# A change to a kernel

A Trainium2 kernel in raw Bass. Each change is traced through the code before it is run; then its result is given, and at the end why.

## The inputs

From the reference program:

~~~python
kernel_name = 'mk_xattn_ffn_d1_seqx_r8_0a059a'
~~~

The reference program's inputs, by name, type and shape:

~~~text
x: float32 [4, 256, 256]
ctx_1024: float32 [4, 256, 128]
L0_xattn_in_proj_w: float32 [256, 128]
L0_xattn_conv_w: float32 [256, 4]
L0_xattn_conv_b: float32 [256]
L0_xattn_x_proj_w: float32 [40, 256]
L0_xattn_dt_proj_w: float32 [256, 8]
L0_xattn_dt_proj_b: float32 [256]
L0_xattn_A_log: float32 [256, 16]
L0_xattn_D: float32 [256]
L0_ffn_Wg: float32 [256, 8]
L0_ffn_w1: float32 [8, 256, 1024]
L0_ffn_w2: float32 [8, 1024, 256]
~~~

## The kernel

This version passes the check below. Parts that the changes do not touch are left out, as marked.

~~~python
from contextlib import ExitStack
import numpy as np
import concourse.bass as bass
from concourse import mybir
F32 = mybir.dt.float32
F32R = mybir.dt.float32r
BF16 = mybir.dt.bfloat16
U32 = mybir.dt.uint32
ALU = mybir.AluOpType
ACT = mybir.ActivationFunctionType
AX = mybir.AxisListType
P = 128
B, L, DM = 4, 256, 256
DC = 128
DI, DS, TAPS, DR = 256, 16, 4, 8
EC = DI // P
T = B * L
TILES = T // P
BT = L // P
NE, TOPK, DFF = 8, 2, 1024
CAP = (5 * T * TOPK // NE + 3) // 4
SLOTS = NE * CAP
ET = (CAP + P - 1) // P
EROWS = [min(P, CAP - t * P) for t in range(ET)]
FC = DFF // P
KC = DM // P
ROW = DM + 2
DROPPED = 8192.0
EPS = 1e-5
CB, DSK, CONVW, ALOG = 0, 1, 2, 2 + TAPS
DTB = ALOG + DS
NCH = DTB + 1
CID, CTRI, CDST = 0, P, 2 * P
CIOTA = CDST + TILES
CBASE = CIOTA + NE
CEND = CBASE + BT * NE
NCONST = CEND + BT * NE
BC = 2 * DS
XPC = 2 * BC
WP = 4
FP = FC // WP
PAIRS = DS // 2
STEPS = B * PAIRS
DRING = 4
CASTS = 2
HRING = 3
SUMS = 2
SLOTS_DA = 2
W1_LATER = 4
EXP_SET = "natural_log_exp_and_others"
YBANK, CBANK, BBANK, WBANK, DABANK = 0, 1, 2, 3, 4
V0BANK = DABANK + 2
XBANK = [CBANK] + [BBANK] * (B - 1)
TOPAT, PLACEAT, PICKAT, SLOTAT = 2 * BT * NE, 4 * BT * NE, 6 * BT * NE, 10 * BT * NE
FAR = 8192.0
HALVED = (0, 1, 3, 9, 17) + tuple(PAIRS * b + p for b in range(1, B) for p in (0, 5)) + (28, 30, 31)
def halves(g):
    return sum(1 for n in HALVED if n <= g)
def c_bank(g):
    return WBANK if g == STEPS - 1 else CBANK
def cols(b):
    return slice(b * L, (b + 1) * L)
def tiles_range(b):
    return range(b * BT, (b + 1) * BT)
def tiles_of(b):
    return slice(b * BT, (b + 1) * BT)
def build(nc, x, ctx_t, inproj_t, xproj_t, dt_small, conv_w, chan, wg, w1, w2, consts, slot_numbers, sel,
          out):
    xe_dram = nc.dram_tensor("expert_rows", [SLOTS, ROW], F32, kind="Internal").ap()
    b_dram = nc.dram_tensor("b_rows", [B, DS, L], F32, kind="Internal").ap()
    with ExitStack() as ctx:
        def alloc(stack, name, shape, dt=F32):
            return stack.enter_context(nc.sbuf_tensor(name, shape, dt))
        def sb(name, shape, dt=F32):
            return alloc(ctx, name, shape, dt)
# ... lines 76 to 121 left out
        def sm(name, shape, dt=F32):
            return alloc(scan_mem, name, shape, dt)
# ... lines 124 to 158 left out
        ps = ctx.enter_context(nc.psum_tensor("ps", [P, 8, 2 * L], F32))
        y = ps[:, YBANK, :].rearrange("p (t e) -> p t e", e=DI)
        def by_chunk(bank):
            return ps[:, bank, :].rearrange("p (c t) -> p c t", c=EC)
        def places(b):
            bank = DABANK if b == B - 1 else BBANK
            return ps[:, bank, 0:BT * NE].rearrange("p (t e) -> p t e", e=NE)
        def decays(r):
            return ps[:, DABANK + 2 * r:DABANK + 2 * r + 2, :]
        s = {n: ctx.enter_context(nc.semaphore(n)) for n in (
# ... lines 169 to 191 left out
            def spread_b(b):
                sp.wait_ge(s["brow_done"], b + 1)
                sp.dma_start(b_dram[b], brow[0:DS, :]).then_inc(s["brow_out"], 16)
                sp.wait_ge(s["brow_out"], 16 * (b + 1))
                if b >= 2:
                    sp.wait_ge(s["dbu_done"], PAIRS * (b - 1) - 1)
                for name, n0, n1 in (("b_lo_in", 0 if b else 2 * CASTS, PAIRS), ("b_hi_in", PAIRS, DS)):
                    sp.dma_start(bsb[b % 2][:, n0:n1, :], b_dram[b:b + 1, n0:n1, :].to_broadcast([P, n1 - n0, L])
                                 ).then_inc(s[name], 16)
            def x1_to_out(b):
                sp.wait_ge(s["x1_done"], b + 1)
                sp.dma_start(out[cols(b)].rearrange("(t p) d -> p t d", p=P), x1[:, tiles_of(b), :]
                             ).then_inc(s["x1_out"], 16)
# ... lines 205 to 218 left out
            def rows_in(e):
                sp.dma_start(xe[:, 0:2, :], xe_dram[e * CAP:e * CAP + 2 * P].rearrange("(t p) r -> p t r", p=P)).then_inc(s["xe_in"], 16)
                sp.dma_start(xe[0:EROWS[2], 2, :], xe_dram[e * CAP + 2 * P:(e + 1) * CAP]).then_inc(s["xe_in"], 16)
# ... lines 222 to 224 left out
            def w1_load(e):
                sp.wait_ge(s["w1hi_done"], WP * e)
                sp.wait_ge(s["w1lo_done"], WP * e)
                sp.dma_start(w1raw[:], w1[e]).then_inc(s["w1_in"], 16)
# ... lines 229 to 256 left out
            def z_rstd(n, tiles):
                pool.wait_ge(s["z_stats"], n)
                nc.gpsimd.tensor_scalar(vz[:, tiles], mvz[:, tiles, 1], EPS, None, ALU.add).then_inc(s["z_var"], 1)
                pool.wait_ge(s["z_var"], n)
                nc.gpsimd.tensor_tensor(rz[:, tiles], vz[:, tiles], nhalf[:, tiles], ALU.pow
                                        ).then_inc(s["z_rstd"], 1)
                pool.wait_ge(s["z_rstd"], n)
                nc.gpsimd.tensor_tensor(pmz[:, tiles], mvz[:, tiles, 0], rz[:, tiles], ALU.mult
                                        ).then_inc(s["z_mean"], 1)
                pool.wait_ge(s["z_mean"], n)
                nc.gpsimd.tensor_scalar(nmz[:, tiles], pmz[:, tiles], -1.0, None, ALU.mult
                                        ).then_inc(s["z_scale"], 1)
# ... lines 269 to 292 left out
            def softplus_d(b):
                pool.wait_ge(s["sp_exp"], b + 1)
                nc.gpsimd.tensor_scalar(spd, spe, 1.0, -1.0, ALU.add, ALU.add).then_inc(s["sp_d"], 1)
            def softplus_w(b):
                pool.wait_ge(s["sp_t"], b + 1)
                pool.wait_ge(s["sp_d"], b + 1)
                nc.gpsimd.tensor_tensor(spt, spt, spd, ALU.subtract).then_inc(s["sp_w"], 1)
            def softplus_delta(b):
                pool.wait_ge(s["sp_ln"], b + 1)
                pool.wait_ge(s["sp_w"], b + 1)
                nc.gpsimd.tensor_tensor(delta[:, :, cols(b)], spl, spt, ALU.add).then_inc(s["delta_done"], EC)
            def delta_u(b):
                pool.wait_ge(s["delta_done"], EC * (b + 1))
                nc.gpsimd.tensor_tensor(du[:, :, cols(b)], delta[:, :, cols(b)], u[:, :, cols(b)], ALU.mult
                                        ).then_inc(s["du_done"], 1)
            def add_x(b):
                pool.wait_ge(s["gate_done"], b + 1)
                nc.gpsimd.tensor_tensor(x1[:, tiles_of(b), :], x1[:, tiles_of(b), :], xnat[:, tiles_of(b), :], ALU.add
                                        ).then_inc(s["x1_done"], 1)
            def row_rstd(b):
                pool.wait_ge(s["ln_var"], b + 1)
                nc.gpsimd.tensor_scalar(vx[:, tiles_of(b)], mvx[:, tiles_of(b), 1], EPS, None, ALU.add
                                        ).then_inc(s["ln_eps"], 1)
                pool.wait_ge(s["ln_eps"], b + 1)
                nc.gpsimd.tensor_tensor(rx[:, tiles_of(b)], vx[:, tiles_of(b)], nhalf[:, tiles_of(b)], ALU.pow
                                        ).then_inc(s["ln_rstd"], 1)
            def send(j):
                b = j // BT
                pool.wait_ge(s["gates_done"], b + 1)
                pool.wait_ge(s["slots_done"], b + 1)
                pool.wait_ge(s["xn_done"], j + 1)
                for k in range(TOPK):
                    nc.gpsimd.indirect_dma_start(
                        xe_dram, bass.IndirectOffsetOnAxis(ap=sloti[:, j, k:k + 1], axis=0),
                        xrow[:, j, k, :], None, bounds_check=SLOTS - 1, oob_is_err=False
                    ).then_inc(s["scattered0"], 16)
# ... lines 329 to 391 left out
            def low_w2(e, m):
                fs = slice(m * FP, (m + 1) * FP)
                pool.wait_ge(s["w2hi_done"], WP * e + m + 1)
                nc.gpsimd.tensor_tensor(w2lo[:, fs, :], w2raw[:, fs, :], w2hi[:, fs, :].bitcast(F32),
                                        ALU.subtract).then_inc(s["w2lo_done"], 1)
            def fetch(e):
                pool.wait_ge(s["meta_done"], 2 * (e + 1 if e else 2))
                if e >= 1:
                    pool.wait_ge(s["res_out"], 16 * ET * e)
                for t in range(ET):
                    nc.gpsimd.indirect_dma_start(
                        so_far[0:EROWS[t], t, :], None, out,
                        bass.IndirectOffsetOnAxis(ap=dst[0:EROWS[t], e * ET + t, :], axis=0),
                        bounds_check=T - 1, oob_is_err=False).then_inc(s[f"so_far_in{t}"], 16)
            def send_results(e):
                for t in range(ET):
                    pool.wait_ge(s["r_done"], ET * e + t + 1)
                    nc.gpsimd.indirect_dma_start(
                        out, bass.IndirectOffsetOnAxis(ap=dst[0:EROWS[t], e * ET + t, :], axis=0),
                        eo[0:EROWS[t], t, :], None, bounds_check=T - 1, oob_is_err=False
                    ).then_inc(s["res_out"], 16)
# ... lines 413 to 436 left out
            def z_silu(tiles, scaled):
                act.wait_ge(s["z_scale"], scaled)
                for j in tiles:
                    ins = nc.scalar.activation(zs[:, j, :], xnat[:, j, :], ACT.Silu,
                                               bias=nmz[:, j:j + 1], scale=rz[:, j:j + 1])
                ins.then_inc(s["zs_done"], 1)
            def u_silu(b, bank):
                act.wait_ge(s["conv_psum"], b)
                for c in range(EC):
                    nc.scalar.activation(u[:, c, cols(b)], by_chunk(bank)[:, c, :], ACT.Silu,
                                         bias=ch[:, c, CB:CB + 1]).then_inc(s["u_done"], 1)
            def hi_rows(b):
                nc.scalar.activation(stack[:, cols(b)], ps[0:XPC, XBANK[b], 0:L], ACT.Copy).then_inc(s["hi_done"], 1)
            def b_rows(b):
                act.wait_ge(s["xp_psum"], b + 1)
                if b:
                    act.wait_ge(s["brow_out"], 16 * b)
                nc.scalar.activation(brow[0:DS, :], ps[0:DS, XBANK[b], 0:L], ACT.Copy).then_inc(s["brow_done"], 1)
            def decay_exps(b, bank):
                act.wait_ge(s["v_psum"], b + 1)
                if b:
                    act.wait_ge(s["delta_done"], EC * b)
                    nc.scalar.activation(spe, by_chunk(bank), ACT.Abs).then_inc(s["sp_abs"], 1)
                else:
                    for c in range(EC):
                        nc.scalar.activation(spe[:, c, :], ps[:, bank + c, 0:L], ACT.Abs,
                                             bias=ch[:, c, DTB:DTB + 1]).then_inc(s["sp_abs"], 1)
                act.wait_ge(s["sp_abs"], EC + b)
                nc.scalar.activation(spe, spe, ACT.Exp, scale=-1.0).then_inc(s["sp_exp"], 1)
            def logs(b):
                act.wait_ge(s["sp_exp"], b + 1)
                nc.scalar.activation(spl, spe, ACT.Ln, bias=1.0).then_inc(s["sp_ln"], 1)
            def z_turned(b):
                act.wait_ge(s["zt_psum"], b + 1)
                nc.scalar.activation(zst[:, tiles_of(b), :], ps[:, WBANK, :].rearrange("p (j d) -> p j d", j=BT),
                                     ACT.Copy).then_inc(s["zt_done"], 1)
            def b_copy(j, bank):
                act.wait_ge(s["b_psum"], j + 1)
                nc.scalar.activation(bsb[0][:, 2 * j:2 * j + 2, :], by_chunk(bank), ACT.Copy
                                     ).then_inc(s["b_done"], 1)
# ... lines 477 to 491 left out
            def x1_turned(b):
                act.wait_ge(s["xt_psum"], b + 1)
                if b:
                    act.wait_ge(s["lg_psum"], b)
                nc.scalar.activation(xnt[:], by_chunk(BBANK), ACT.Copy).then_inc(s["xt_done"], 1)
            def normalise(j):
                act.wait_ge(s["ln_scale"], j // BT + 1)
                nc.scalar.activation(xrow[:, j, :, 0:DM],
                                     x1[:, j:j + 1, :].to_broadcast([P, TOPK, DM]), ACT.Identity,
                                     bias=nmx[:, j:j + 1], scale=rx[:, j:j + 1]).then_inc(s["xn_done"], 1)
            def row_scales(b):
                act.wait_ge(s["ln_rstd"], b + 1)
                nc.scalar.activation(nrx[:, tiles_of(b)], rx[:, tiles_of(b)], ACT.Copy, scale=-1.0
                                     ).then_inc(s["ln_neg"], 1)
                act.wait_ge(s["ln_neg"], b + 1)
                for j in range(b * BT, (b + 1) * BT):
                    ins = nc.scalar.activation(nmx[:, j:j + 1], mvx[:, j, 0:1], ACT.Copy, scale=nrx[:, j:j + 1])
                ins.then_inc(s["ln_scale"], 1)
            def top_exp(b):
                if b < B - 1:
                    act.wait_ge(s["oh_done"], b + 1)
                    for j in range(b * BT, (b + 1) * BT):
                        ins = nc.scalar.activation(ntop[:, j:j + 1], top[:, j, 0:1], ACT.Copy, scale=nrx[:, j:j + 1])
                    ins.then_inc(s["top_bias"], 1)
                act.wait_ge(s["top_bias"], b + 1)
                for j in range(b * BT, (b + 1) * BT):
                    ins = nc.scalar.activation(etop[:, j, :], top[:, j, :], ACT.Exp, bias=ntop[:, j:j + 1],
                                               scale=rx[:, j:j + 1])
                ins.then_inc(s["top_exp"], 1)
            def weigh(b):
                act.wait_ge(s["weights_sum"], b + 1)
                act.wait_ge(s["const_done"], 1)
                for j in tiles_range(b):
                    ins = nc.scalar.activation(xrow[:, j, :, DM], etop[:, j, 0:TOPK], ACT.Copy,
                                               scale=rsum[:, j:j + 1])
                ins.then_inc(s["gates_done"], 1)
            def split_w1(e, m):
                fs = slice(m * FP * P, (m + 1) * FP * P)
                act.wait_ge(s["w1_in"], 16 * (e + 1))
                act.wait_ge(s["h_psum"], FC * e)
                nc.scalar.activation(w1hi[:, :, fs], w1raw[:, :, fs], ACT.Copy
                                     ).then_inc(s["w1hi_done"], 1)
            def split_w2(e, m):
                fs = slice(m * FP, (m + 1) * FP)
                act.wait_ge(s["w2_in"], 16 * (e + 1))
                act.wait_ge(s["o_psum"], e)
                nc.scalar.activation(w2hi[:, fs, :], w2raw[:, fs, :], ACT.Copy).then_inc(s["w2hi_done"], 1)
# ... lines 539 to 560 left out
            def skip_rows(b):
                act.wait_ge(s["u_done"], EC * (b + 1))
                if b:
                    act.wait_ge(s["opened"], b)
                for c in range(EC):
                    ins = nc.scalar.activation(skip[:, c, :], u[:, c, cols(b)], ACT.Copy,
                                               scale=ch[:, c, DSK:DSK + 1])
                ins.then_inc(s["skip_done"], 1)
            skip_rows(0)
            def silu_pieces(b, bank, tiles, scaled):
                nc.scalar.preload_act_table(ACT.Silu)
                u_silu(b, bank)
                z_silu(tiles, scaled)
                nc.scalar.preload_act_table_set(EXP_SET)
# ... lines 575 to 624 left out
            def second_row(j):
                nc.scalar.activation(xrow[:, j, 1, 0:DM], x1[:, j, :], ACT.Identity,
                                     bias=nmx[:, j:j + 1], scale=rx[:, j:j + 1]).then_inc(s["xn_done"], 1)
            def rows_hi(e):
                act.wait_ge(s["xet_psum"], e + KC)
                nc.scalar.activation(xthi[:, :, bass.ds(e * CAP, CAP)], ps[:, 6:8, 0:CAP], ACT.Copy
                                     ).then_inc(s["xthi_done"], 1)
            def hidden_hi(e, f):
                act.wait_ge(s["h_psum"], e * FC + f + 1)
                nc.scalar.activation(hthi[:, f, :], ps[:, f % 4, 0:CAP], ACT.Relu).then_inc(s["hthi_done"], 1)
# ... lines 635 to 642 left out
                    rows_hi(e + 1)
                    for m in range(FP if first else 0, WP):
                        split_w1(e + 1, m)
                    act.wait_ge(s["o_psum"], e + 1)
                    nc.scalar.activation(eot[:], ps[:, 4:6, 0:CAP], ACT.Copy).then_inc(s["o_done"], 1)
            for c in range(KC):
                act.wait_ge(s["xet_psum"], c + 1)
                nc.scalar.activation(xthi[:, c, 0:CAP], ps[:, 6 + c, 0:CAP], ACT.Copy
                                     ).then_inc(s["xthi_done"], 1)
            for j in tiles_range(B - 1):
                second_row(j)
            expert(0, True, False)
            with act.Fori(1, NE - 1) as e:
                expert(e, False, False)
            expert(NE - 1, False, True)
        @block.tensor
        def _(pe):
            pe.wait_ge(s["ones_made"], 1)
            def keep_clock(n, bank):
                for _ in range(n):
                    nc.tensor.matmul(ps[:, bank, 0:P], onesf[:], onesf[:], start=True, stop=True)
            def x_proj(b, c, bank):
                return nc.tensor.matmul(ps[0:XPC, bank, 0:L], xps[:, c, :], u[:, c, cols(b)],
                                        start=(c == 0), stop=(c == EC - 1))
            def dt_bias(bank):
                for c in range(EC):
                    for t in range(BT):
                        nc.tensor.matmul(by_chunk(bank)[:, c, t * P:(t + 1) * P], dtb[:, c * P:(c + 1) * P], ident,
                                         start=(c == 0 and t == 0), stop=False, is_transpose=True,
                                         skip_group_check=True)
            def dt_part(b, k, bank):
                for c in range(EC):
                    ins = nc.tensor.matmul(by_chunk(bank)[:, c, :], wdt[:, k, c * P:(c + 1) * P],
                                           u[:, k, cols(b)], start=False, stop=(k == EC - 1),
                                           skip_group_check=True)
                return ins
            def first_dt(k):
                for c in range(EC):
                    ins = nc.tensor.matmul(ps[:, V0BANK + c, 0:L], wdt[:, k, c * P:(c + 1) * P], u[:, k, cols(0)],
                                           start=(k == 0), stop=(k == EC - 1))
                return ins
            def conv(b, c, bank):
                acc = by_chunk(bank)[:, c, :]
                for k in range(TAPS):
                    ins = nc.tensor.matmul(acc[:, k:L], cwb[:, TAPS - 1 - k, c * P:(c + 1) * P],
                                           ctxs[:, b * L:(b + 1) * L - k], start=(c == 0 and k == 0),
                                           stop=(k == TAPS - 1), skip_group_check=True)
                if c == EC - 1:
                    ins.then_inc(s["conv_psum"], 1)
            def z_turn(b):
                for n in range(2 * BT):
                    j, c = 2 * b + n // 2, n % 2
                    ins = nc.tensor.transpose(
                        ps[:, WBANK, n * P:(n + 1) * P],
                        zs[:, 2 * b + c, (j % 2) * P:(j % 2 + 1) * P], ident)
                ins.then_inc(s["zt_psum"], 1)
            def b_cast(j, bank):
                for i in range(2):
                    n = 2 * j + i
                    for c in range(EC):
                        ins = nc.tensor.matmul(ps[:, bank, i * L:(i + 1) * L], xps[:, c, n:n + 1].to_broadcast([P, P]),
                                               u[:, c, cols(0)], start=(i == 0 and c == 0), stop=(c == EC - 1),
                                               skip_group_check=True)
                ins.then_inc(s["b_psum"], 1)
            def c_cast(g):
                b, p = divmod(g, PAIRS)
                pe.wait_ge(s["stack_done"], b + 1)
                if g == STEPS - 1:
                    pe.wait_ge(s["zt_done"], B)
                elif g:
                    pe.wait_ge(s["mult_done"], g)
                for i in range(2):
                    n = DS + 2 * p + i
                    ins = nc.tensor.matmul(ps[:, c_bank(g), i * L:(i + 1) * L], sels[:, n:n + 1].to_broadcast([XPC, P]),
                                           stack[:, cols(b)], start=(i == 0), stop=True, skip_group_check=True)
                ins.then_inc(s["c_psum"], 1)
            def open_sums(b):
                pe.wait_ge(s["skip_done"], b + 1)
                for t in range(BT):
                    for c in range(EC):
                        ins = nc.tensor.matmul(y[:, t, c * P:(c + 1) * P], skip[:, c, t * P:(t + 1) * P], ident,
                                               start=(t == 0 and c == 0), stop=False, is_transpose=True,
                                               skip_group_check=True)
                ins.then_inc(s["opened"], 1)
            def add_state(g):
                for c in range(EC):
                    if g == STEPS - 1 and c == 0:
                        pe.wait_ge(s["mult_half"], 1)
                    else:
                        pe.wait_ge(s["mult_done"], g + 1)
                    for t in range(BT):
                        for i in range(2):
                            ins = nc.tensor.matmul(y[:, t, c * P:(c + 1) * P],
                                                   hc[g % SUMS][:, c, i, t * P:(t + 1) * P], ident, start=False,
                                                   stop=(g % PAIRS == PAIRS - 1), is_transpose=True,
                                                   skip_group_check=True)
                return ins
            def add_zeros(n):
                for i in range(n):
                    nc.tensor.matmul(y[:, i % BT, 0:P], fill[:, 0:P], onesf[:], start=False, stop=False,
                                     skip_group_check=True)
            def turn(rows, first, last):
                for c in range(KC):
                    for t in range(BT):
                        ins = nc.tensor.matmul(
                            ps[:, BBANK, (2 * c + t) * P:(2 * c + t + 1) * P],
                            rows[:, t, c * P:(c + 1) * P], ident, start=(first and c == 0 and t == 0), stop=last,
                            is_transpose=True, skip_group_check=True)
                return ins
            def turn_x1(b):
                pe.wait_ge(s["x1_done"], b + 1)
                turn(x1[:, tiles_of(b), :], True, True).then_inc(s["xt_psum"], 1)
            def logits(b):
                pe.wait_ge(s["wg_done"], 1)
                pe.wait_ge(s["xt_done"], b + 1)
                for t in range(BT):
                    for c in range(KC):
                        ins = nc.tensor.matmul(ps[:, BBANK, t * NE:(t + 1) * NE],
                                               xnt[:, c, t * P:(t + 1) * P], wgs[:, c, :],
                                               start=(t == 0 and c == 0), stop=(c == KC - 1),
                                               skip_group_check=True)
                ins.then_inc(s["lg_psum"], 1)
            def counts_so_far(b):
                before = places(b)
                nc.tensor.matmul(before, onesf[0:1, :], cst[0:1, CBASE:CBASE + BT * NE].rearrange("p (t e) -> p t e", e=NE),
                                 start=True, stop=False, skip_group_check=True)
                for k in range(TOPK):
                    for j in range(b * BT):
                        nc.tensor.matmul(before, ones[:], oh[:, j:j + 1, k, :].to_broadcast([P, BT, NE]),
                                         start=False, stop=False, skip_group_check=True)
            def counts(b):
                pe.wait_ge(s["oh_done"], b + 1)
                before = places(b)
                if b < B - 1:
                    counts_so_far(b)
                for k in range(TOPK):
                    last = nc.tensor.matmul(before, tri[:], oh[:, tiles_of(b), k, :], start=False, stop=False,
                                            skip_group_check=True)
                    for t in range(1, BT):
                        last = nc.tensor.matmul(before[:, t:BT, :], ones[:], oh[:, b * BT:(b + 1) * BT - t, k, :],
                                                start=False, stop=False, skip_group_check=True)
                last.then_inc(s["pos_psum"], 1)
            keep_clock(6, V0BANK)
            pe.wait_ge(s["inp_in"], 16)
            pe.wait_ge(s["ctx_in0"], 16)
            for c, bank in ((0, WBANK), (1, CBANK)):
                nc.tensor.matmul(ps[:, bank, 0:L], inps[:, c * P:(c + 1) * P], ctxs[:, cols(0)],
                                 start=True, stop=True).then_inc(s["xe0_psum"], 1)
            keep_clock(2, BBANK)
            pe.wait_ge(s["dts_in"], 16)
            for k in range(EC):
                ins = nc.tensor.matmul(ps[:, YBANK, k * DI:(k + 1) * DI], dts[:, DI + k * P:DI + (k + 1) * P],
                                       dts[:, 0:DI], start=(k == 0), stop=True, skip_group_check=True)
            ins.then_inc(s["wdt_psum"], 1)
            keep_clock(6, BBANK)
            pe.wait_ge(s["wdt_done"], 1)
            for k in range(EC):
                pe.wait_ge(s["u_done"], k + 1)
                ins = first_dt(k)
            ins.then_inc(s["v_psum"], 1)
            def project(b, bank):
                for c in range(EC):
                    ins = x_proj(b, c, bank)
                ins.then_inc(s["xp_psum"], 1)
            pe.wait_ge(s["xps_in"], 16)
            b_cast(0, BBANK)
            project(0, XBANK[0])
            b_cast(1, WBANK)
            pe.wait_ge(s["ctx_in"], 16)
            pe.wait_ge(s["cw_done"], 1)
            conv(1, 0, YBANK)
            pe.wait_ge(s["sel_done"], 1)
            pe.wait_ge(s["brow_done"], 1)
            c_cast(0)
            conv(1, 1, YBANK)
            pe.wait_ge(s["small_in"], 32)
            pe.wait_ge(s["b_done"], 1)
            for c in range(KC):
                ins = nc.tensor.matmul(ps[:, BBANK, 0:NE], onesf[:], wgs[:, c, :], start=(c == 0),
                                       stop=(c == KC - 1))
            ins.then_inc(s["wg_psum"], 1)
            for g in range(STEPS):
                b, p = divmod(g, PAIRS)
                nb = b + 1
                if b >= 1:
                    if p == (3 if b == B - 1 else 4):
                        logits(b - 1)
                    if p == (4 if b == B - 1 else 6):
                        counts(b - 1)
                if g + 1 < STEPS - 1:
                    c_cast(g + 1)
                if g == STEPS - 3:
                    c_cast(STEPS - 1)
                if p == 0:
                    if b == 0:
                        pe.wait_ge(s["u_done"], 2 * EC)
                    else:
                        pe.wait_ge(s["gate_done"], b)
                    open_sums(b)
                add_state(g).then_inc(s["ysum_done"], 1)
                if b == B - 1 and p in (2, 3, 4, 5):
                    if p == 2:
                        pe.wait_ge(s["fill_made"], 1)
                    add_zeros((4, 4, 6, 2)[p - 2])
                if b == 0 and p == 1:
                    pe.wait_ge(s["u_done"], EC * 2)
                    pe.wait_ge(s["wg_done"], 1)
                    pe.wait_ge(s["b_done"], CASTS)
                    pe.wait_ge(s["dtb_in"], 16)
                    project(1, XBANK[1])
                    dt_bias(WBANK)
                    dt_part(1, 0, WBANK)
                    dt_part(1, 1, WBANK).then_inc(s["v_psum"], 1)
                if b >= 1 and nb < B:
                    if p == 0:
                        pe.wait_ge(s["zt_done"], b)
                        dt_bias(WBANK)
                        dt_part(nb, 0, WBANK)
                    if p == 1:
                        dt_part(nb, 1, WBANK).then_inc(s["v_psum"], 1)
                if b + 2 < B and p in (3, 4):
                    pe.wait_ge(s["sp_t"], nb + 1)
                    conv(b + 2, p - 3, WBANK)
                if p == (6, 6, 5, 1)[b]:
                    pe.wait_ge(s["zs_done"], (1, 2, 3, 3)[b])
                    if b + 2 < B:
                        pe.wait_ge(s["u_done"], EC * (b + 3))
                    elif nb < B:
                        pe.wait_ge(s["sp_t"], nb + 1)
                    else:
                        pe.wait_ge(s["zt_done"], b)
                    z_turn(b)
                if b == B - 1 and p == 4:
                    pe.wait_ge(s["slots_done"], B - 1)
                    turn(xnat[:, tiles_of(B - 1), :], True, False)
                if b + 2 < B and p == 7:
                    if b:
                        pe.wait_ge(s["slots_done"], b)
                    project(b + 2, XBANK[b + 2])
                if b >= 1 and p == (1 if b == B - 1 else 2):
                    if nb < B:
                        pe.wait_ge(s["stack_done"], nb + 1)
                        pe.wait_ge(s["brow_done"], nb + 1)
                    else:
                        pe.wait_ge(s["slots_done"], b - 1)
                    turn_x1(b - 1)
            def place_rows(c):
                for t in range(ET):
                    nc.tensor.matmul(ps[:, 6 + c, t * P:(t + 1) * P],
                                     xe[:, t, c * P:(c + 1) * P], ident, start=(t == 0), stop=False,
                                     is_transpose=True, skip_group_check=True)
            pe.wait_ge(s["scan_done"], SLOTS_DA + STEPS)
            keep_clock(4, DABANK + 1)
            pe.wait_ge(s["gate_done"], B)
            turn(zst[:, tiles_of(B - 1), :], False, True).then_inc(s["xt_psum"], 1)
            pe.wait_ge(s["oh_done"], B - 1)
            counts_so_far(B - 1)
            logits(B - 1)
            keep_clock(4, DABANK + 1)
            counts(B - 1)
            keep_clock(2, DABANK + 1)
            pe.wait_ge(s["xe_zeroed"], 1)
            pe.wait_ge(s["xe_in"], 32)
            place_rows(0)
            place_rows(1)
            def split_mm(out_, hi_a, lo_a, hi_b, lo_b, start, stop):
                nc.tensor.matmul(out_, hi_a, hi_b, start=start, stop=False)
                nc.tensor.matmul(out_, hi_a, lo_b, start=False, stop=False)
                return nc.tensor.matmul(out_, lo_a, hi_b, start=False, stop=stop)
            def turn_rows(e):
                pe.wait_ge(s["xe_in"], 32 * (e + 1))
                for c in range(KC):
                    for t in range(ET):
                        ins = nc.tensor.transpose(ps[:, 6 + c, t * P:(t + 1) * P], xe[:, t, c * P:(c + 1) * P], ident)
                ins.then_inc(s["xet_psum"], 1)
            def turn_results(e):
                for t in range(ET):
                    for c in range(KC):
                        ins = nc.tensor.transpose(
                            ps[0:EROWS[t], 6 + t // 2, (t % 2) * DM + c * P:(t % 2) * DM + (c + 1) * P],
                            eot[:, c, t * P:t * P + EROWS[t]], ident)
                return ins
            def expert(e, first, last):
                slots = bass.ds(e * CAP, CAP)
                def hidden_part(f, c):
                    fs = slice(f * P, (f + 1) * P)
                    return split_mm(ps[:, f % 4, 0:CAP], w1hi[:, c, fs], w1lo[:, c, fs],
                                    xthi[:, c, slots], xtlo[:, c, slots], c == 0, c == KC - 1)
                if first:
                    for c in range(KC - 1):
                        pe.wait_ge(s["xthi_done"], c + 1)
                        for f in range(4):
                            if c == 0 and f % FP == 0:
                                pe.wait_ge(s["w1lo_done"], f // FP + 1)
                            fs = slice(f * P, (f + 1) * P)
                            for k, part in enumerate((w1hi, w1lo)):
                                nc.tensor.matmul(ps[:, f, 0:CAP], part[:, c, fs], xthi[:, c, slots],
                                                 start=(c == 0 and k == 0), stop=False)
                        pe.wait_ge(s["xtlo_done"], c + 1)
                        for f in range(4):
                            fs = slice(f * P, (f + 1) * P)
                            nc.tensor.matmul(ps[:, f, 0:CAP], w1hi[:, c, fs], xtlo[:, c, slots],
                                             start=False, stop=(c == KC - 1))
                    pe.wait_ge(s["xthi_done"], KC)
                    pe.wait_ge(s["xtlo_done"], KC)
                    for f in range(4):
                        hidden_part(f, KC - 1).then_inc(s["h_psum"], 1)
                else:
                    pe.wait_ge(s["xthi_done"], e + KC)
                    pe.wait_ge(s["xtlo_done"], e + KC)
                for f in range(4 if first else 0, FC):
                    if f % FP == 0:
                        pe.wait_ge(s["w1hi_done"], WP * e + f // FP + 1)
                        pe.wait_ge(s["w1lo_done"], WP * e + f // FP + 1)
                    if f >= 4:
                        pe.wait_ge(s["htlo_done"], e * FC + f - 3)
                    for c in range(KC):
                        ins = hidden_part(f, c)
                    ins.then_inc(s["h_psum"], 1)
                    if f == 1 and not first:
                        pe.wait_ge(s["o_done"], e)
                        turn_results(e - 1).then_inc(s["r_psum"], 1)
                if not last and not first:
                    pe.wait_ge(s["r_done"], ET * e)
                    turn_rows(e + 1)
                def out_part(f, c):
                    cs = slice(c * P, (c + 1) * P)
                    return split_mm(ps[:, 4 + c, 0:CAP], w2hi[:, f, cs], w2lo[:, f, cs],
                                    hthi[:, f, :], htlo[:, f, :], f == 0, f == FC - 1)
                def last_part(f, t):
                    rows = slice(t * P, t * P + EROWS[t])
                    return split_mm(ps[0:EROWS[t], 4 + t, 0:DM], hthi[:, f, rows], htlo[:, f, rows],
                                    w2hi[:, f, :], w2lo[:, f, :], f == 0, f == FC - 1)
                for t in range(ET if last else 1):
                    if last and t == ET - 1:
                        pe.wait_ge(s["r_done"], ET * e)
                    for f in range(FC):
                        if first and f == 6:
                            turn_rows(1)
                        if t == 0:
                            if f % FP == 0:
                                pe.wait_ge(s["w2hi_done"], WP * e + f // FP + 1)
                                pe.wait_ge(s["w2lo_done"], WP * e + f // FP + 1)
                            pe.wait_ge(s["htlo_done"], e * FC + f + 1)
                        if last:
                            ins = last_part(f, t)
                        else:
                            for c in range(KC):
                                ins = out_part(f, c)
                    ins.then_inc(s["last_psum" if last else "o_psum"], 1)
            def take(part, t, c, last):
                return nc.tensor.matmul(ps[:, 6 + c, 0:CAP], part[:, t, c * P:(c + 1) * P], takes[:, t, :],
                                        start=False, stop=last, skip_group_check=True)
            for t in range(BT):
                pe.wait_ge(s["takes_done"], t + 1)
                pe.wait_ge(s["rowhi_done"], t + 1)
                for c in range(KC):
                    take(rowhi, t, c, False)
            for t in range(BT):
                pe.wait_ge(s["rowlo_done"], t + 1)
                for c in range(KC):
                    ins = take(rowlo, t, c, t == BT - 1)
                    if t == BT - 1:
                        ins.then_inc(s["xet_psum"], 1)
            keep_clock(3, DABANK + 1)
            pe.wait_ge(s["slots_done"], B)
            expert(0, True, False)
            with pe.Fori(1, NE - 1) as e:
                expert(e, False, False)
            expert(NE - 1, False, True)
        @block.vector
        def _(dve):
            linked = [0]
            def link(ins):
                linked[0] += 1
                ins.then_inc(s["dve_step"], 1)
                dve.wait_ge(s["dve_step"], linked[0])
            def open_slot(r):
                nc.vector.memset(decays(r).rearrange("p b (n t) -> p b n t", t=L)[:, :, :, 0:1], 0.0
                                 ).then_inc(s["scan_done"], 1)
            def z_stats(tiles):
                for j in tiles:
                    ins = nc.vector.bn_stats(stats[:, j, :], xnat[:, j, :])
                return ins
            def z_variance(tiles, ins):
                link(ins)
                for j in tiles:
                    ins = nc.vector.bn_aggr(mvz[:, j, :], stats[:, j, :])
                ins.then_inc(s["z_stats"], 1)
            def lo_rows(b):
                dve.wait_ge(s["hi_done"], b + 1)
                dve.wait_ge(s["brow_done"], b + 1)
                nc.vector.tensor_tensor(stack[BC:2 * BC, cols(b)], ps[BC:2 * BC, XBANK[b], 0:L],
                                        stack[BC:2 * BC, cols(b)].bitcast(F32), ALU.subtract
                                        ).then_inc(s["stack_done"], 1)
            def softplus_t(b, bank):
                dve.wait_ge(s["sp_exp"], b + 1)
                if b:
                    dve.wait_ge(s["delta_done"], EC * b)
                nc.vector.scalar_tensor_tensor(out=spt, in0=by_chunk(bank), scalar=0.0, in1=spe,
                                               op0=ALU.max, op1=ALU.add).then_inc(s["sp_t"], 1)
            open_slot(0)
            nc.vector.memset(xe[EROWS[2]:P, 2, :], 0.0).then_inc(s["xe_zeroed"], 1)
            dve.wait_ge(s["ch_in"], 16)
# ... lines 1047 to 1123 left out
            def gate_y(b):
                dve.wait_ge(s["zt_done"], b + 1)
                dve.wait_ge(s["ysum_done"], PAIRS * (b + 1))
                rows = (zst if b == B - 1 else x1)[:, tiles_of(b), :]
                nc.vector.tensor_tensor(rows, y[:], zst[:, tiles_of(b), :], ALU.mult).then_inc(s["gate_done"], 1)
            def row_stats(b):
                dve.wait_ge(s["x1_done"], b + 1)
                for j in range(b * BT, (b + 1) * BT):
                    ins = nc.vector.bn_stats(stats[:, j, :], x1[:, j, :])
                return ins
            def variance(b, ins):
                link(ins)
                for j in range(b * BT, (b + 1) * BT):
                    ins = nc.vector.bn_aggr(mvx[:, j, :], stats[:, j, :])
                ins.then_inc(s["ln_var"], 1)
# ... lines 1139 to 1142 left out
                def lg(j):
                    return ps[:, BBANK, (j % BT) * NE:(j % BT + 1) * NE]
# ... lines 1145 to 1186 left out
            def sum_weights(b):
                tiles = tiles_of(b)
                dve.wait_ge(s["top_exp"], b + 1)
                link(nc.vector.tensor_reduce(rsum[:, tiles], etop[:, tiles, :], AX.X, ALU.add))
                nc.vector.reciprocal(rsum[:, tiles], rsum[:, tiles]).then_inc(s["weights_sum"], 1)
            def low_w1(e, m):
                fs = slice(m * FP * P, (m + 1) * FP * P)
                dve.wait_ge(s["w1hi_done"], WP * e + m + 1)
                nc.vector.tensor_tensor(w1lo[:, :, fs], w1raw[:, :, fs], w1hi[:, :, fs].bitcast(F32),
                                        ALU.subtract).then_inc(s["w1lo_done"], 1)
# ... lines 1197 to 1247 left out
            def low_w2(e, m):
                fs = slice(m * FP, (m + 1) * FP)
                dve.wait_ge(s["w2hi_done"], WP * e + m + 1)
                if e or m:
                    dve.wait_ge(s["w2lo_done"], WP * e + m)
                nc.vector.tensor_tensor(w2lo[:, fs, :], w2raw[:, fs, :], w2hi[:, fs, :].bitcast(F32),
                                        ALU.subtract).then_inc(s["w2lo_done"], 1)
            def metas(e, first):
                if first:
                    dve.wait_ge(s["meta_in"], 32)
                else:
                    dve.wait_ge(s["xe_in"], 32 * (e + 1))
                for t0, t1, rows in ((0, 2, P), (2, 3, EROWS[2])):
                    tiles = bass.ds(e * ET + t0, t1 - t0)
                    two = meta0[0:rows, t0:t1, :] if first else xe[0:rows, t0:t1, DM:ROW]
                    nc.vector.tensor_copy(gates[0:rows, tiles, :], two[:, :, 0:1])
                    nc.vector.tensor_copy(dst[0:rows, tiles, :], two[:, :, 1:2]
                                          ).then_inc(s["meta_done"], 1)
            def rows_lo(e):
                slots = bass.ds(e * CAP, CAP)
                dve.wait_ge(s["xthi_done"], e + KC)
                nc.vector.tensor_tensor(xtlo[:, :, slots], ps[:, 6:8, 0:CAP], xthi[:, :, slots].bitcast(F32),
                                        ALU.subtract).then_inc(s["xtlo_done"], 1)
            def hidden_lo(e, f):
                dve.wait_ge(s["hthi_done"], e * FC + f + 1)
                nc.vector.scalar_tensor_tensor(out=htlo[:, f, :], in0=ps[:, f % 4, 0:CAP], scalar=0.0,
                                               in1=hthi[:, f, :].bitcast(F32), op0=ALU.max,
                                               op1=ALU.subtract).then_inc(s["htlo_done"], 1)
            def gated_rows(e):
                dve.wait_ge(s["r_psum"], e + 1)
                for t in range(ET):
                    dve.wait_ge(s[f"so_far_in{t}"], 16 * (e + 1))
                    rows = slice(0, EROWS[t])
                    nc.vector.scalar_tensor_tensor(
                        out=eo[rows, t, :], in0=ps[rows, 6 + t // 2, (t % 2) * DM:(t % 2 + 1) * DM],
                        scalar=gates[rows, bass.ds(e * ET + t, 1), 0], in1=so_far[rows, t, :],
                        op0=ALU.mult, op1=ALU.add).then_inc(s["r_done"], 1)
            def last_rows():
                for t in range(ET):
                    dve.wait_ge(s["last_psum"], t + 1)
                    dve.wait_ge(s[f"so_far_in{t}"], 16 * NE)
                    rows = slice(0, EROWS[t])
                    nc.vector.scalar_tensor_tensor(
                        out=eo[rows, t, :], in0=ps[rows, 4 + t, 0:DM], scalar=gates[rows, (NE - 1) * ET + t:(NE - 1) * ET + t + 1, 0],
                        in1=so_far[rows, t, :], op0=ALU.mult, op1=ALU.add).then_inc(s["r_done"], 1)
# ... lines 1293 to 1322 left out
def kernel(x, ctx_1024, L0_xattn_in_proj_w, L0_xattn_conv_w, L0_xattn_conv_b, L0_xattn_x_proj_w,
# ... lines 1324 to 1327 left out
    def by_chunk(a):
        a = np.asarray(a)
        return a.reshape(a.shape[0] // P, P, -1).transpose(1, 0, 2)
# ... lines 1331 to 1343 left out
    consts[:, CBASE:CEND] = np.tile(CAP * np.arange(NE), BT)
    consts[:, CEND:NCONST] = np.tile(CAP * np.arange(1, NE + 1), BT)
    arrays = {
# ... lines 1347 to 1358 left out
        "sel": np.tile(np.eye(BC, dtype=np.float32), (2, 1)),
# ... lines 1360 to 1362 left out
    for name, a in arrays.items():
        a = np.ascontiguousarray(a)
        feed["in_" + name] = a
        ins[name] = nc.dram_tensor("in_" + name, a.shape, mybir.dt.from_np(a.dtype), kind="ExternalInput").ap()
    out = nc.dram_tensor("out", [T, DM], F32, kind="ExternalOutput").ap()
# ... lines 1368 to 1371 left out
~~~

## The check

Each version is built for the chip and then run in the instruction-level simulator with its race detector on. The run must end, and the outputs must be finite and agree with the reference within bounds. A version can fail by a data race, a semaphore race, a deadlock, NaN or inf, wrong values, a read of memory that it has not written, or a refusal by the build. The simulator fills memory that was never written with NaN and refuses most reads of bytes that still belong to an earlier tile.

## Change 1, to the kernel above

~~~diff
--- before.py
+++ after.py
@@ -840,10 +840,12 @@
                         pe.wait_ge(s["gate_done"], b)
                     open_sums(b)
                 add_state(g).then_inc(s["ysum_done"], 1)
-                if b == B - 1 and p in (2, 3, 4, 5):
-                    if p == 2:
+                if b == B - 2 and p in (3, 4, 5, 6, 7):
+                    if p == 3:
                         pe.wait_ge(s["fill_made"], 1)
-                    add_zeros((4, 4, 6, 2)[p - 2])
+                    add_zeros(4)
+                if b == B - 1 and p in (0, 2, 3, 4, 5):
+                    add_zeros((4, 0, 4, 4, 6, 2)[p])
                 if b == 0 and p == 1:
                     pe.wait_ge(s["u_done"], EC * 2)
                     pe.wait_ge(s["wg_done"], 1)
~~~

### Trace

1. The diff has one hunk, in the `for g in range(STEPS)` loop on the tensor queue.
   - Removed: the wait on `fill_made` at b=3, p=2 (g=26).
   - Added: for b=2 and p=3..7 (g=19..23), `add_zeros(4)` after `add_state(g)`, with the `fill_made` wait moved to g=19.
   - Altered: for b=3, `add_zeros` also runs at p=0 (g=24), indexed by `p` in a six-entry tuple.
   - Touched: PSUM bank `YBANK` = 0 through `y[:, i % BT, 0:P]`, SBUF `fill` and `onesf`, semaphore `fill_made`. No new semaphore or buffer.

2. Tuple index. `(4, 0, 4, 4, 6, 2)[p]` gives 4 at p=0 and 4, 4, 6, 2 at p=2, 3, 4, 5. The old `[p - 2]` gave 4, 4, 6, 2 at the same steps. Index 1 is never used. The only b=3 difference is four more matmuls at g=24.

3. Operands. Each call is `nc.tensor.matmul(y[:, i % BT, 0:P], fill[:, 0:P], onesf[:], start=False, stop=False, ...)`, exactly as existing calls at g=26..29. The output is 128 columns in one bank and both operands are in SBUF. The form is unchanged, and `start=False` clears no bits.

4. Is `fill` written before its first read? The tensor queue's first read is now g=19, and the wait `pe.wait_ge(s["fill_made"], 1)` comes just before it. Later reads follow on the same queue. The writer of `fill` and what precedes it are in left-out lines. If that writer waited on tensor work after g=19, the wait would block for ever; the printed lines show no such dependence, so this stays unverified.

5. Do the zeros spoil the sums? At g=19 the bank has been opened by `open_sums(2)` at g=16, whose first matmul has `start=(t == 0 and c == 0)`, and all 512 columns are then written. A further matmul without the first flag adds zero where the bit is set, as the Trainium skill's PSUM page states. `onesf` is finite, so zeros times ones leave y as it was, provided `fill` holds zeros. The value question closes.

6. First trip and middle trip, b=2. At g=19, `add_state(19).then_inc(s["ysum_done"], 1)` brings `ysum_done` to 20, then four matmuls write y. At g=21 the count is 22. `gate_y(2)` waits for `PAIRS * (b + 1)` = 24, so no Vector read of y for b=2 can start yet. The previous read, `gate_y(1)`, is closed by `pe.wait_ge(s["gate_done"], 2)` at g=16.

7. Last trip, g=23 (p=7). `add_state(23)` carries the increment to 24. Only then does the queue issue `add_zeros(4)`, writing y[:, 0, 0:P], y[:, 1, 0:P], and both again. These four have no increment. Who may read y from that moment? `gate_y(2)`:
   `dve.wait_ge(s["zt_done"], b + 1)` needs 3, `dve.wait_ge(s["ysum_done"], PAIRS * (b + 1))` needs 24, then `tensor_tensor(rows, y[:], zst[...], ALU.mult)`.
   `z_turn(2)` was issued at p=5 (g=21), so `zt_done` can reach 3 without the new matmuls. Both waits can therefore be met while the four matmuls are in flight. The Vector read covers all of bank 0, which the tensor engine is still writing.

8. Could something else order them? The next tensor wait on the gate, `pe.wait_ge(s["gate_done"], b)` with b=3, is at g=24 before `open_sums(3)`, after the zeros were issued. It protects the opening and not the zeros. In the other direction, `c_cast(25)` is issued at g=24 before that wait, and its `c_psum` increment follows the zeros in matmul order. A Vector instruction that waited for it ahead of `gate_y(2)` would order the pair, but `mult` and the order of the Vector calls are left out. `c_cast(24)` is issued before `add_state(23)`, so its signal gives nothing. On the printed waits of `gate_y` nothing covers the zeros.

9. The PSUM page says a tensor write and a Vector read of one bank and quadrant at once raise a collision error, even where the bytes differ or the data written is zero. Adding zero therefore does not make the overlap harmless.

10. Remaining place: g=24. The zeros come after `open_sums(3)`, which follows `gate_done` 3, and `gate_y(3)` needs `ysum_done` 32. That count comes at g=31, and zeros at p=5 (g=29) precede it on the same queue. Matmuls complete in program order by the tensor-engine page, so the b=3 additions are safe.

11. Weighing. The b=3 trips and g=19..22 hold. The p=7 trip places writes to bank 0 after the increment that releases `gate_y(2)`, with no signal of their own. Less likely are a hang at the earlier `fill_made` wait, or an unseen Vector wait that happens to cover the pair. The forecast is a data race on the y bank at g=23.

Verdict before the run: it fails with a data race (chance of passing: 13 in 100).

### Result

The version failed with a data race.

~~~text
PsumBankConflict: PSUM bank conflict (core 0): DVE READ(ps) and the earlier PE WRITE(ps) both use PSUM bank 0, partitions 0-31, and nothing orders them: the earlier instruction is PE instruction #404 and engine DVE is only synchronized with PE instructions through #400.
Prior Instruction I-1898 :  PE Matmult out=[dt.float32@ps_set+256:[[4096, 128], [1, 128]]] in=[dt.float32@onesf_set:[[128, 128], [1, 128]], dt.float32@fill_set:[[258, 128], [1, 128]]] start_tensor_calc=False stop_tensor_calc=False tile_size=(128, 128) tile_position=(0, 0) 
Current Instruction I-2995 : DVE TensorTensor wait:S[ysum_done]>=24 out=[dt.float32@x1_set+1024:[[2048, 128], [1, 512]]] in=[dt.float32@ps_set:[[4096, 128], [1, 512]], dt.float32@zst_set+1024:[[2048, 128], [1, 512]]] op=AluOpType.mult  update:S[gate_done]++1
~~~

## Trying a fix

Step 7 found it. PE #404, `ps_set+256`, is the last of the four zero matmuls at g=23. `ysum_done` 24 synchronizes DVE only through #400, the end of `add_state(23)`. The zeros must precede the increment that releases `gate_y(2)`; issuing them before `add_state(23)` keeps them and the count.

~~~diff
--- before.py
+++ after.py
@@ -840,6 +840,8 @@
                         pe.wait_ge(s["gate_done"], b)
                     open_sums(b)
+                if b == B - 2 and p == PAIRS - 1:
+                    add_zeros(4)
                 add_state(g).then_inc(s["ysum_done"], 1)
-                if b == B - 2 and p in (3, 4, 5, 6, 7):
+                if b == B - 2 and p in (3, 4, 5, 6):
                     if p == 3:
                         pe.wait_ge(s["fill_made"], 1)
~~~

The last write to bank 0 for b=2 is now the matmul that raises `ysum_done` to 24, so `gate_y(2)` follows all four zero matmuls. The bank is open at g=23 and its earlier reader was covered by `gate_done` 2. The `fill_made` wait stays at g=19, and no count changes. The zeros wait on nothing new. What remains is a fault at g=24 or later hidden by the first stop, which the printed waits do not suggest. Chance of passing: 93 in 100.

The patched version passed the check.

The run confirms that the four zero matmuls at g=23, now issued before `add_state(23)`, are ordered before `gate_y(2)`; the patched version was not run on a chip. The patch cures the fault and keeps every added zero matmul. It gives up having zeros between `add_state(23)` and the `gate_done` wait at g=24, and puts the count of 24 behind them. The try says that the zeros must precede the increment that releases `gate_y(2)`, which is stricter than the rule: the count of 24 could instead be raised by the last of the zeros, or the zeros could carry a signal of their own that `gate_y(2)` waits for.

## Why change 1 failed

The deciding rule, from the code and the message, is that an increment covers its own matmul and the earlier ones on the queue, not those issued after it. Before the change, zeros ran only at b=3, p=2..5, ahead of the count of 32 that `gate_y(3)` waits for.

A run on a chip would be harmed if the two overlapped: the Trainium skill's PSUM page gives `PSUM_COLLISION` and mostly wrong read data for a tensor write beside a Vector read in one bank and quadrant. Whether they overlap in time on a chip was not run.

The trace in hindsight. Steps 7 and 8 decided it, and their finding for g=23 holds. Step 9 credits the PSUM page with the case of zero data; that page states its collision rule without regard to the data written, so the conclusion of step 9 stands. Step 8 left open whether an unseen Vector wait covered the pair; the message settles that none did. Step 2 calls the four matmuls at g=24 the only difference at b=3, but the `fill_made` wait at g=26 is also gone, as step 1 lists; the wait at g=19 comes earlier on the same queue, so nothing is lost. Step 4 left the writer of `fill` unverified, and step 5 assumed that `fill` holds zeros. The patched version keeps the earlier `fill_made` wait at p=3 and the zeros at g=19..23 and g=24, so in the simulator the possible hang and wrong sums did not occur.

To carry over. When matmuls, fillers included, are added to a PSUM bank after an instruction that signals a count, check at each step whether that count is the one that releases the bank's reader; at that step the added writes have no order with the read unless another signal covers them.
